# Masked self-attention, context attention and nested-width attention with layer norms

A Trainium2 kernel in raw Bass, and a series of changes to it. Each change is traced through the code, then its result is given.

The kernel runs sixteen batches through a software pipeline: in step t, stage P projects batch t, stage A runs the first attention on batch t - 1, stage B the second on batch t - 2, and stages C1 and C the third on batches t - 2 and t - 3. Each engine has its own block and executes `run` for every step, with fixed steps at both ends and a `Fori` loop between them. The tensor engine forms projections, scores and products in the PSUM banks `row_ps`, `col_ps`, `acc` and `misc`; the vector engine takes row maxima, divisions and layer-norm statistics; the scalar engine evacuates banks and applies exponentials. The gpsimd engine masks probabilities and takes inverse square roots, while sync and scalar issue the DMAs. Order between engines comes from counting semaphores raised with `.then_inc` and awaited with `wait_ge`, also where one engine must wait for its own earlier result.

## The inputs

The reference program's inputs, by name, type and shape:

~~~text
x: float32 [16, 256, 256]
ctx_1024: float32 [16, 256, 256]
L0_attn_w_qkv: float32 [768, 256]
L0_attn_w_out: float32 [256, 256]
L0_xattn_wq_w: float32 [256, 256]
L0_xattn_wq_b: float32 [256]
L0_xattn_wk_w: float32 [256, 256]
L0_xattn_wk_b: float32 [256]
L0_xattn_wv_w: float32 [256, 256]
L0_xattn_wv_b: float32 [256]
L0_ffn_router_prob: float32 [4, 512, 4]
L0_ffn_norm_w: float32 [256]
L0_ffn_norm_b: float32 [256]
L0_ffn_q_w: float32 [256, 256]
L0_ffn_q_b: float32 [256]
L0_ffn_k_w: float32 [256, 256]
L0_ffn_k_b: float32 [256]
L0_ffn_v_w: float32 [256, 256]
L0_ffn_v_b: float32 [256]
L0_ffn_o_w: float32 [256, 256]
L0_ffn_o_b: float32 [256]
~~~

## The kernel

This version passes the check below. Parts that the changes do not touch are left out, as marked.

~~~python
from contextlib import ExitStack
import concourse.bass as bass
from concourse import mybir
F32 = mybir.dt.float32
BF16 = mybir.dt.bfloat16
ALU = mybir.AluOpType
ACT = mybir.ActivationFunctionType
AX = mybir.AxisListType
NB, S, D = 16, 256, 256
P = 128
H1, D1 = 16, D // 16
H3, D3 = 8, D // 8
PREFIX = 16
EPS = 1e-5
NEG = -1.0e30
Q1_PARTS, K1_PARTS = (0, 0, 1, 1, 0, 2), (0, 1, 0, 1, 2, 0)
Q3_PARTS, K3_PARTS = ((0, 0, 1), (1, 0, 2)), ((0, 1, 0), (1, 2, 0))
MROW = 96
NESTED = ((128, 0, 0, 128), (64, 0, 128, 192), (32, 0, 192, 256), (128, 1, 0, 64))
NESTED_OUT = ((0, 128, 0, 0, 128), (0, 64, 0, 128, 256), (0, 64, 1, 0, 64), (64, 128, 1, 0, 32))
Q3_USED = (256, 192, 128, 128, 64, 64, 64, 64)
T3_BANKS = (((0, 0), (1, 256), (4, 448)), ((2, 0), (3, 128), (5, 256), (6, 320), (7, 384)))
T3_COLS = (512, 448)
LAG = {"P": 0, "A": 1, "B": 2, "C1": 2, "C": 3}
CONST_COLS = {}
# ... lines 26 to 30 left out
CONST_W = _at
def build(nc, xT, x, ctxT, consts, w1_qkvT, w1_oT, w2_qT, w2_kT, w2_vT, b2, bv2, w3_qT, w3_kT, w3_vT,
          w3_oT, b3, bv3, bo3, out):
    with ExitStack() as ctx:
        def sb(name, shape, dt=F32):
            return ctx.enter_context(nc.sbuf_tensor(name, shape, dt))
        def psum(name, shape):
            return ctx.enter_context(nc.psum_tensor(name, shape, F32))
        def sem(name):
            return ctx.enter_context(nc.semaphore(name))
        parts1_dram = nc.dram_tensor("parts1_dram", [6, D, S], BF16, kind="Internal").ap()
        parts3_dram = nc.dram_tensor("parts3_dram", [6, D, S], BF16, kind="Internal").ap()
# ... lines 43 to 51 left out
        CST = sb("CST", [P, CONST_W])
        ident = CST[:, CONST_COLS["ident"][0]:CONST_COLS["ident"][1]]
        identb = sb("identb", [P, P], BF16)
        MASKS = {"mask_q0": ("causal",) * 4, "mask_k0": ("bandT",) * 2}
        masks = {n: sb(n, [P, P * len(MASKS[n])], BF16) for n in MASKS}
        mask_last = CST[:, CONST_COLS["band"][0]:CONST_COLS["causal"][1]]
        ones_lo = CST[:, CONST_COLS["ones"][0]:CONST_COLS["ones"][0] + 32]
        ones_hi = CST[:, CONST_COLS["ones"][0] + 32:CONST_COLS["ones"][1]]
        ones32 = sb("ones32", [P, 32])
        minus_half = sb("minus_half", [P, 2])
        XT = sb("XT", [P, 2, S])
        XR = sb("XR", [P, 2, D])
        parts1 = sb("parts1", [P, 2, 3, 2, S], BF16)
        rest1 = sb("rest1", [P, 2, 2 * S])
        V1 = sb("V1", [P, 2, H1, 32])
        Q1, K1 = sb("Q1", [P, 2, H1, S], BF16), sb("K1", [P, 2, H1, S], BF16)
        nmax1 = sb("nmax1", [P, 2, H1])
        unused = sb("unused", [P, H1, S])
        nmaxp1 = sb("nmaxp1", [P, 2, 32], BF16)
        mrow1 = sb("mrow1", [P, S], BF16)
        PT1 = sb("PT1", [P, 2, 3, 512])
        rsum1 = sb("rsum1", [P, 2, S])
        OT1 = sb("OT1", [P, 2, S])
        Y1, X1 = sb("Y1", [P, 2, D]), sb("X1", [P, 2, D])
        CT = sb("CT", [P, 2, S])
        X1T, Q2, K2 = sb("X1T", [P, 2, S]), sb("Q2", [P, 2, S]), sb("K2", [P, 2, S])
        V2 = sb("V2", [P, 2, D])
        nmax2, bias2 = sb("nmax2", [P, 2]), sb("bias2", [P, 2])
        sum2, rsum2 = sb("sum2", [P, 2]), sb("rsum2", [P, 2])
        P2, PT2 = sb("P2", [P, 3, P]), sb("PT2", [P, 3, P])
        Y2, X2, Z2 = sb("Y2", [P, 2, D]), sb("X2", [P, 2, D]), sb("Z2", [P, 2, D])
        XN = sb("XN", [P, 2, S])
        parts3 = sb("parts3", [P, 2, 3, 2, S], BF16)
        rest3 = sb("rest3", [P, 2, 2 * S])
        V3 = sb("V3", [P, 2, D])
        Q3, K3 = sb("Q3", [P, 2, H3, S], BF16), sb("K3", [P, 2, H3, S], BF16)
        nmax3 = sb("nmax3", [P, 2, H3])
        nmaxp3 = sb("nmaxp3", [P, 2, 32], BF16)
        mrow3 = sb("mrow3", [P, S], BF16)
        PT3 = sb("PT3", [P, 2, 2, 512])
        rsum3 = sb("rsum3", [P, 2, S])
        OT3 = sb("OT3", [P, 2, S])
        Y3, OUT = sb("Y3", [P, 2, D]), sb("OUT", [P, 2, D])
        stats = sb("stats", [P, 4, 2, 6])
        mv = sb("mv", [P, 4, 2, 2])
        vare = sb("vare", [P, 4, 2])
        rstd = sb("rstd", [P, 4, 2])
        nmean, shift = sb("nmean", [P, 4, 2]), sb("shift", [P, 4, 2])
        fence, pool_fence = sb("fence", [P, 16]), sb("pool_fence", [P, 12])
        row_ps = psum("row_ps", [P, 2, 512])
        col_ps = psum("col_ps", [P, 2, 512])
        acc = psum("acc", [P, 2, 2, S])
        misc = psum("misc", [P, 2, 512])
        w1_in, consts_in, weights_in, weights3_in = (
            sem(n) for n in ("w1_in", "consts_in", "weights_in", "weights3_in"))
        xT_in, x_in, ctxT_in = sem("xT_in"), sem("x_in"), sem("ctxT_in")
        q_out1, k_out1, q_out3, k_out3 = (sem(n) for n in ("q_out1", "k_out1", "q_out3", "k_out3"))
        stacks1_in, stacks3_in = sem("stacks1_in"), sem("stacks3_in")
        out_stored = sem("out_stored")
        const_ready, pool_ready = sem("const_ready"), sem("pool_ready")
        proj1, scores1, mrows1, scoresT1, pv1, attn1 = (
            sem(n) for n in ("proj1", "scores1", "mrows1", "scoresT1", "pv1", "attn1"))
        proj2, attn2 = sem("proj2"), sem("attn2")
        proj3, scores3, mrows3, scoresT3, pv3, attn3 = (
# ... lines 116 to 131 left out
        FILLS = {"A2_0": ("r0", "A", max1, N_SC1, N_SC1 - 1), "A2_1": ("r1", "A", max1, N_SC1, N_SC1),
# ... lines 133 to 143 left out
        BANKS = {"m0": misc[:, 0, :], "m1": misc[:, 1, :], "r0": row_ps[:, 0, :], "r1": row_ps[:, 1, :]}
        def bank_of(fill):
            return BANKS[FILLS[fill][0]]
        def fixed(t):
            return type(t) is int
        def on(stage, t):
            return not fixed(t) or 0 <= t - LAG[stage] < NB
        def wait(eng, s, n):
            if not fixed(n) or n > 0:
                eng.wait_ge(s, n)
# ... lines 154 to 167 left out
        def steps(eng, run):
            for t in range(4):
                run(t, t % 2)
            with eng.Fori(4, NB - 1, 2) as t:
                run(t, 0)
                run(t + 1, 1)
            for t in range(NB, NB + LAG["C"]):
                run(t, t % 2)
        def wait_weights(eng, t):
            if fixed(t) and t == 1:
                eng.wait_ge(weights_in, 16 * 6)
            if fixed(t) and t == 2:
                eng.wait_ge(weights3_in, 16 * 10)
        block = ctx.enter_context(nc.Block())
        @block.sync
        def _(sp):
            n = 0
            def load(dst, src, landed):
                sp.dma_start(dst, src).then_inc(landed, 16)
            def load_weights(pairs, landed):
                for dst, src in pairs:
                    load(dst[:], src.rearrange("(k p) o -> p k o", p=P), landed)
# ... lines 190 to 195 left out
            def load_weights3():
                load_weights(((W3q, w3_qT), (W3k, w3_kT), (W3v, w3_vT), (W3o, w3_oT)), weights3_in)
                load(B3[:], b3, weights3_in)
                load(B3v[:], bv3.partition_broadcast(P), weights3_in)
                sp.wait_ge(pool_ready, 8)
                for r0, r1, tile, f0, f1 in NESTED_OUT:
                    load(B3o[r0:r1, tile, f0:f1], bo3[f0:f1].partition_broadcast(r1 - r0), weights3_in)
            def run(t, odd):
                p, a, b, c1, c = (t - LAG[x] for x in ("P", "A", "B", "C1", "C"))
                def count(n):
                    return n if fixed(n) else sp.snap(n)
                def bounce_out(scratch, parts, i, wrote):
                    sp.dma_start(scratch[3 * i:3 * i + 3].rearrange("s (m p) t -> p s m t", p=P),
                                 parts[:, i, :, :, :]).then_inc(wrote, 16)
                def stack(dst, scratch, which, width, landed):
                    for r, part in enumerate(which):
                        sp.dma_start(dst[width * r:width * r + width, :, :], scratch[part].rearrange(
                            "(h d) t -> d h t", d=width)).then_inc(landed, 16)
                if on("A", t):
                    wait(sp, ln1, count((a - 1) * N_LN1 + 2))
                    sp.dma_start(XR[:], x[:, bass.ds(count(a * 2), 2), :]).then_inc(x_in, 16)
                if on("P", t):
                    wait(sp, stacks1_in, count(192 * p))
                    sp.wait_ge(low1, count(2 * p + 1))
                    bounce_out(parts1_dram, parts1, 0, q_out1)
                    sp.wait_ge(low1, count(2 * p + 2))
                    bounce_out(parts1_dram, parts1, 1, k_out1)
                    sp.wait_ge(q_out1, count(16 * p + 16))
                    stack(Q1[:, odd], parts1_dram, Q1_PARTS, D1, stacks1_in)
                    sp.wait_ge(k_out1, count(16 * p + 16))
                    stack(K1[:, odd], parts1_dram, [3 + x for x in K1_PARTS], D1, stacks1_in)
                if fixed(t) and t == 0:
                    load_weights3()
                if on("A", t):
                    wait(sp, proj2, count(5 * a))
                    sp.dma_start(CT[:], ctxT[:, :, bass.ds(count(a * S), S)]).then_inc(ctxT_in, 16)
                if on("C1", t):
                    wait(sp, pv3, count(c1))
                if on("C", t):
                    sp.wait_ge(out_ready, count(2 * c + 2))
                    sp.dma_start(out[:, bass.ds(count(c * 2), 2), :], OUT[:]).then_inc(out_stored, 16)
                if on("C1", t):
                    sp.wait_ge(low3, count(2 * c1 + 1))
                    bounce_out(parts3_dram, parts3, 0, q_out3)
                    sp.wait_ge(low3, count(2 * c1 + 2))
                    bounce_out(parts3_dram, parts3, 1, k_out3)
                    sp.wait_ge(q_out3, count(16 * c1 + 16))
                    for j in range(2):
                        stack(Q3[:, j, :, :], parts3_dram, Q3_PARTS[j], D3, stacks3_in)
                    sp.wait_ge(k_out3, count(16 * c1 + 16))
                    for j in range(2):
                        stack(K3[:, j, :, :], parts3_dram, [3 + x for x in K3_PARTS[j]], D3, stacks3_in)
            steps(sp, run)
            sp.wait_ge(out_stored, 16 * NB)
        @block.gpsimd
        def _(pool):
            for zeroed in (V1, XN, OT3, nmax3, nmaxp3, B3o):
                nc.gpsimd.memset(zeroed[:], 0.0).then_inc(pool_ready, 1)
            nc.gpsimd.memset(ones32[:], 1.0).then_inc(pool_ready, 1)
            nc.gpsimd.memset(minus_half[:], -0.5).then_inc(pool_ready, 1)
            pool.wait_ge(pool_ready, 8)
            def select(t, j):
                a = t - LAG["A"]
                g, f = j // 3, j % 3
                pool.wait_ge(exp1, N_T1 * a + j + 1)
                nc.gpsimd.tensor_tensor(pool_fence[:, j:j + 1], minus_half[:, 0:1], minus_half[:, 0:1], ALU.add)
                p = PT1[:, g % 2, f, :]
                if f < 2:
                    p = p.rearrange("p (u w q) -> p u w q", u=2, w=2)[:, :, 0, :]
                else:
                    p = p.rearrange("p (u q) -> p u q", u=4)
                nc.gpsimd.affine_select(p, p, [[0, 2 if f < 2 else 4], [1, P]], ALU.is_ge, fill_zero, base=0,
                                        channel_multiplier=-1).then_inc(select1, 1)
            fill_zero = pool.to_reg(0.0)
            def low_part(rest, parts, mid, low, i, n):
                pool.wait_ge(mid, n)
                nc.gpsimd.tensor_tensor(parts[:, i, 2, :, :].rearrange("p m t -> p (m t)"), rest[:, i, :],
                                        parts[:, i, 1, :, :].rearrange("p m t -> p (m t)"),
                                        ALU.subtract).then_inc(low, 1)
            def root(i, ready, n, seq):
                pool.wait_ge(ready, n)
                nc.gpsimd.tensor_tensor(rstd[:, i, :], vare[:, i, :], minus_half[:], ALU.pow)\
                    .then_inc(rstd_ready[i], 1)
                pool.wait_ge(rstd_ready[i], 2 * seq + 1)
                nc.gpsimd.tensor_tensor(shift[:, i, :], nmean[:, i, :], rstd[:, i, :], ALU.mult)\
                    .then_inc(rstd_ready[i], 1)
            def run(t, odd):
                wait_weights(pool, t)
                p, a, b, c1, c = (t - LAG[x] for x in ("P", "A", "B", "C1", "C"))
                if on("B", t):
                    root(0, ln1, N_LN1 * b + N_LN1, b)
                if on("P", t):
                    for i in range(2):
                        low_part(rest1, parts1, mid1, low1, i, 2 * p + i + 1)
                for j in range(N_T1):
                    if on("A", t):
                        select(t, j)
                    if on("B", t) and j == 1:
                        root(1, ln2, N_LN2 * b + N_LN2, b)
                    if on("B", t) and j == 5:
                        root(2, ln2b, N_LN2B * b + N_LN2B, b)
                    if on("C", t) and j == 8:
                        root(3, ln3, N_LN3 * c + N_LN3, c)
                if on("C1", t):
                    for i in range(2):
                        low_part(rest3, parts3, mid3, low3, i, 2 * c1 + i + 1)
                if on("C1", t):
                    pool.wait_ge(x2_ready, 2 * c1 + 2)
                    if on("C", t):
                        pool.wait_ge(out_ready, 2 * c + 2)
                    nc.gpsimd.tensor_tensor(Y3[:], X2[:], B3o[:], ALU.add).then_inc(y3_ready, 1)
                    pool.wait_ge(y3_ready, 2 * c1 + 1)
                    nc.gpsimd.tensor_tensor(Y3[:], Y3[:], X2[:], ALU.add).then_inc(y3_ready, 1)
            steps(pool, run)
        @block.scalar
        def _(act):
            def mid_part(rest, parts, evac, n, mid, i):
                act.wait_ge(evac, n)
                nc.scalar.activation(parts[:, i, 1, :, :].rearrange("p m t -> p (m t)"), rest[:, i, :],
                                     ACT.Copy).then_inc(mid, 1)
            def norm_end(i, y, dst, seq, ready):
                act.wait_ge(rstd_ready[i], 2 * seq + 2)
                for q in range(2):
                    nc.scalar.activation(dst[:, q, :], y[:, q, :], ACT.Identity, bias=shift[:, i, q:q + 1],
                                         scale=rstd[:, i, q:q + 1]).then_inc(ready, 1)
            def biased(dst, i, fill):
                for m in range(2):
                    nc.scalar.activation(dst[:, m, :], bank_of(fill)[:, m * S:m * S + S],
                                         ACT.Identity, bias=B2[:, i, m:m + 1]).then_inc(act2, 1)
            def high_part(t, i, fill):
                act.wait_ge(proj1, 3 * t + 1 + i)
                nc.scalar.activation(parts1[:, i, 0, :, :].rearrange("p m t -> p (m t)"), bank_of(fill),
                                     ACT.Copy).then_inc(high1, 1)
            def run(t, odd):
                wait_weights(act, t)
                b = t - LAG["B"]
                if on("P", t) and not (fixed(t) and t == 0):
                    act.wait_ge(proj1, 3 * t)
                    act.dma_start(XT[:], xT[:, :, bass.ds(t * S, S)]).then_inc(xT_in, 16)
                if on("B", t):
                    act.wait_ge(proj2, 5 * b + 1)
                    biased(K2, 1, "K2")
                    norm_end(0, Y1, X1, b, x1_ready)
                    act.wait_ge(proj2, 5 * b + 2)
                    nc.scalar.activation(X1T[:].rearrange("p m t -> p (m t)"), bank_of("X1T"),
                                         ACT.Copy).then_inc(act2, 1)
                    act.wait_ge(proj2, 5 * b + 3)
                    biased(Q2, 0, "Q2")
                if on("P", t):
                    high_part(t, 0, "Pq")
                    mid_part(rest1, parts1, evac1, N_EV1 * t + 1, mid1, 0)
                if on("B", t):
                    act.wait_ge(max2, 3 * b + 3)
                    for q, (lo, hi) in enumerate(((0, 128), (128, 384))):
                        nc.scalar.activation(P2[:].rearrange("p c k -> p (c k)")[:, lo:hi],
# ... lines 351 to 356 left out
                if on("B", t):
                    act.wait_ge(attn2, 2 * b + 1)
                    nc.scalar.activation(PT2[:].rearrange("p c k -> p (c k)"), bank_of("PT2")[:, 0:384],
                                         ACT.Copy).then_inc(pT2, 1)
                if on("C", t):
                    c = t - LAG["C"]
                    for j in range(N_T3):
                        act.wait_ge(scoresT3, N_T3 * c + j + 1)
                        n = T3_COLS[j % 2]
                        nc.scalar.activation(PT3[:, j // 2, j % 2, 0:n], col_ps[:, j % 2, 0:n], ACT.Exp,
                                             scale=1.0 / 16.0).then_inc(exp3, 1)
                a, c = t - LAG["A"], t - LAG["C"]
                for j in range(N_T1):
                    if on("A", t):
                        act.wait_ge(scoresT1, N_T1 * a + j + 1)
                        if j % 3 == 0:
                            wait(act, pv1, 4 * a - 1 + j // 3)
                        nc.scalar.activation(PT1[:, (j // 3) % 2, j % 3, :], col_ps[:, j % 2, :], ACT.Exp,
                                             scale=0.25).then_inc(exp1, 1)
# ... lines 376 to 379 left out
                    if on("C", t) and j == 9:
                        wait(act, out_stored, 16 * c)
                        norm_end(3, Y3, OUT, c, out_ready)
                if on("C1", t):
                    c = t - LAG["C1"]
                    act.wait_ge(proj3, 4 * c + 1)
                    for rows, k, t0, t1 in NESTED:
                        nc.scalar.activation(XN[0:rows, k, t0:t1], bank_of("Z")[0:rows, k * S + t0:k * S + t1],
                                             ACT.Identity, bias=B3[0:rows, 1, k:k + 1],
                                             scale=B3[0:rows, 0, k:k + 1]).then_inc(xn_ready, 1)
                if on("P", t):
                    act.wait_ge(proj1, 3 * t + 3)
                    if on("A", t):
                        act.wait_ge(pv1, 4 * a + 4)
                    elif fixed(t) and t == 0:
                        act.wait_ge(pool_ready, 1)
                    v = bank_of("Pv").rearrange("p (kg w u d) -> p kg w u d", kg=4, w=2, u=4)
                    dst = V1[:].rearrange("p k (g w u) e -> p (k g) w u e", g=2, w=2)
# ... lines 398 to 400 left out
                if on("C1", t):
                    for i in range(2):
                        act.wait_ge(proj3, 4 * c + 2 + i)
                        for m in range(2):
                            nc.scalar.activation(parts3[:, i, 0, m, :], bank_of(("C1q", "C1k")[i])[:, m * S:m * S + S],
# ... lines 406 to 409 left out
        def _(dve):
            dve.wait_ge(consts_in, 16)
            cst = lambda n, lo=0, hi=P: CST[lo:hi, CONST_COLS[n][0]:CONST_COLS[n][1]]
            nc.vector.tensor_copy(identb[:], ident).then_inc(const_ready, 1)
            for i in range(2):
                nc.vector.tensor_copy(K1[MROW:P, i, :, :], cst("pick1", MROW, P).unsqueeze(2).broadcast_to([32, H1, S]))\
                    .then_inc(const_ready, 1)
            nc.vector.tensor_copy(K3[MROW:P, 0, :, :], cst("pick3", MROW, P).unsqueeze(2).broadcast_to([32, H3, S]))\
                .then_inc(const_ready, 1)
            for n, blocks in MASKS.items():
                for i, block_mask in enumerate(blocks):
                    nc.vector.tensor_copy(masks[n][:, i * P:i * P + P], cst(block_mask)).then_inc(const_ready, 1)
            def norm(i, y, s, base, n):
                for q in range(2):
                    nc.vector.bn_stats(stats[:, i, q, :], y[:, q, :]).then_inc(s, 1)
                dve.wait_ge(s, base + n + 2)
                nc.vector.memset(fence[:, N_SC1 + i:N_SC1 + i + 1], 0.0)
                for q in range(2):
                    nc.vector.bn_aggr(mv[:, i, q, :], stats[:, i, q, :]).then_inc(s, 1)
                dve.wait_ge(s, base + n + 4)
                nc.vector.tensor_scalar(vare[:, i, :], mv[:, i, :, 1], EPS, None, ALU.add).then_inc(s, 1)
                nc.vector.tensor_scalar(nmean[:, i, :], mv[:, i, :, 0], -1.0, None, ALU.mult).then_inc(s, 1)
            def split_max(nmax, nmaxp, heads, maxes, n_max, split, base):
                dve.wait_ge(maxes, n_max)
                nc.vector.tensor_copy(nmaxp[:, :, 0:heads], nmax[:]).then_inc(split, 1)
                dve.wait_ge(split, base + 1)
                nc.vector.tensor_tensor(nmaxp[:, :, heads:2 * heads], nmax[:], nmaxp[:, :, 0:heads],
                                        ALU.subtract).then_inc(split, 1)
            def copy_max(mrow, fill, ready, n, copied):
                dve.wait_ge(ready, n)
                nc.vector.tensor_copy(mrow[MROW:P, :], bank_of(fill)[MROW:P, :].bitcast(BF16)[:, 0:S])\
                    .then_inc(copied, 1)
            def spread_max(mrow, dst, heads, copied, n):
                dve.wait_ge(copied, n)
                nc.vector.tensor_copy(dst, mrow[MROW:P, :].unsqueeze(1).broadcast_to([32, heads, S]))\
                    .then_inc(copied, 1)
            def row_maxima(j, heads, dst, scores, n, done):
                dve.wait_ge(scores, n)
                nc.vector.tensor_reduce(dst, row_ps[:, j % 2, :].rearrange("p (h k) -> p h k", h=heads),
                                        AX.X, ALU.max, negate=True).then_inc(done, 1)
            def masked_maxima(j, nmax, scores, n):
                dve.wait_ge(scores, n)
                nc.vector.memset(fence[:, j:j + 1], 0.0)
                for u in range(2):
                    h = 2 * (j - 4) + u
                    last = nc.vector.tensor_tensor_reduce(
                        unused[:, h, :], row_ps[:, j % 2, u * S:u * S + S], mask_last[:], -1.0, 3.0e38,
                        ALU.add, ALU.min, nmax[:, 1, h:h + 1])
                last.then_inc(max1, 1)
            def rest1_of(t, i, fill):
                dve.wait_ge(high1, 2 * t + i + 1)
                nc.vector.tensor_tensor(rest1[:, i, :], bank_of(fill), parts1[:, i, 0, :, :].rearrange(
                    "p m t -> p (m t)"), ALU.subtract).then_inc(evac1, 1)
            def rest3_of(c1, i, fill):
                dve.wait_ge(high3, 4 * c1 + 2 * i + 2)
                for m in range(2):
                    nc.vector.scalar_tensor_tensor(
                        out=rest3[:, i, m * S:m * S + S], in0=bank_of(fill)[:, m * S:m * S + S],
                        scalar=B3[:, 2 + i, m:m + 1], in1=parts3[:, i, 0, m, :],
                        op0=ALU.add, op1=ALU.subtract).then_inc(evac3, 1)
            def add_row(dst, fill, row, done):
                nc.vector.tensor_tensor(dst[:], bank_of(fill).rearrange("p (m f) -> p m f", m=2),
                                        row[:].unsqueeze(1).broadcast_to([P, 2, D]), ALU.add).then_inc(done, 1)
            def divide1(a, half):
                dve.wait_ge(pv1, 4 * a + 2 * half + 2)
                nc.vector.reciprocal(rsum1[:, half, :], acc[:, half, 1, :]).then_inc(norm1, 1)
                dve.wait_ge(norm1, 4 * a + 2 * half + 1)
                nc.vector.tensor_tensor(OT1[:, half, :], acc[:, half, 0, :], rsum1[:, half, :],
                                        ALU.mult).then_inc(norm1, 1)
            def run(t, odd):
# ... lines 480 to 502 left out
                if on("B", t):
                    dve.wait_ge(proj2, 5 * b + 4)
                    for q, (lo, hi) in enumerate(((0, 128), (128, 384))):
                        nc.vector.tensor_reduce(nmax2[:, q:q + 1], bank_of("S2")[:, lo:hi], AX.X, ALU.max,
                                                negate=True).then_inc(max2, 1)
                    dve.wait_ge(max2, 3 * b + 2)
                    nc.vector.tensor_scalar(bias2[:], nmax2[:], 1.0 / 16.0, None, ALU.mult).then_inc(max2, 1)
                if on("C", t):
                    copy_max(mrow3, "mT3", mrows3, c + 1, mcopy3)
# ... lines 512 to 519 left out
                if on("B", t):
                    dve.wait_ge(act2, N_ACT2 * b + 7)
                    nc.vector.reciprocal(rsum2[:], sum2[:]).then_inc(rec2, 1)
                    dve.wait_ge(rec2, b + 1)
                    dve.wait_ge(attn2, 2 * b + 2)
                    dve.wait_ge(x1_ready, 2 * b + 2)
                    for q in range(2):
                        nc.vector.scalar_tensor_tensor(out=Y2[:, q, :], in0=bank_of("Y2")[:, q * D:q * D + D],
                                                       scalar=rsum2[:, q:q + 1], in1=X1[:, q, :],
                                                       op0=ALU.mult, op1=ALU.add).then_inc(ln2, 1)
                    dve.wait_ge(ln2, N_LN2 * b + 2)
                    norm(1, Y2, ln2, N_LN2 * b, 2)
                if on("C", t):
                    dve.wait_ge(pv3, c + 1)
                    for rows, k, t0, t1 in NESTED:
                        nc.vector.reciprocal(rsum3[0:rows, k, t0:t1], acc[0:rows, k, 1, t0:t1]).then_inc(norm3, 1)
                    dve.wait_ge(norm3, 8 * c + 4)
                    for rows, k, t0, t1 in NESTED:
# ... lines 538 to 542 left out
                if on("C", t):
                    dve.wait_ge(attn3, c + 1)
                    dve.wait_ge(y3_ready, 2 * c + 2)
                    for r0, r1, tile, f0, f1 in NESTED_OUT:
                        nc.vector.tensor_tensor(Y3[r0:r1, tile, f0:f1], bank_of("C4")[r0:r1, tile * D + f0:tile * D + f1],
                                                Y3[r0:r1, tile, f0:f1], ALU.add).then_inc(ln3, 1)
                    dve.wait_ge(ln3, N_LN3 * c + 4)
                    norm(3, Y3, ln3, N_LN3 * c, 4)
                if on("A", t):
# ... lines 552 to 558 left out
                if on("A", t):
                    dve.wait_ge(attn1, a + 1)
                    dve.wait_ge(x_in, 16 * a + 16)
                    for q in range(2):
                        nc.vector.tensor_tensor(Y1[:, q, :], bank_of("A4")[:, q * D:q * D + D], XR[:, q, :],
                                                ALU.add).then_inc(ln1, 1)
                if on("C1", t):
                    dve.wait_ge(proj3, 4 * c1 + 4)
# ... lines 567 to 569 left out
        def _(pe):
            mm = nc.tensor.matmul
            def tokens_by_feature(fill, w, xt, i, cols=S):
                m, k = i // 2, i % 2
                n = S if k == 0 else cols
                return mm(bank_of(fill)[:, m * S:m * S + n], w[:, k, m * P:m * P + P], xt[:, k, 0:n],
                          start=(k == 0), stop=(k == 1), skip_group_check=True)
            def features_by_token(fill, w, xt):
                for q in range(2):
                    for k in range(2):
                        last = mm(bank_of(fill)[:, q * D:q * D + D], xt[:, k, q * P:q * P + P], w[:, k, 0:D],
                                  start=(k == 0), stop=(k == 1))
                return last
            def turn(fill, src):
                for k in range(2):
                    for q in range(2):
                        last = nc.tensor.transpose(bank_of(fill)[:, k * S + q * P:k * S + q * P + P],
                                                   src[:, q, k * P:k * P + P], ident)
                return last
            def project(t, fill, ready, n, w, xt, i, done):
                if i == 0:
                    pe.wait_ge(ready, n)
                    bank_free(pe, t, fill)
                last = tokens_by_feature(fill, w, xt, i)
                if i == 3:
                    last.then_inc(done, 1)
            def Z(t):
                c = t - LAG["C1"]
                pe.wait_ge(z2_ready, 2 * c + 2)
                bank_free(pe, t, "Z")
                turn("Z", Z2).then_inc(proj3, 1)
            def C1_qk(t):
                c = t - LAG["C1"]
                pe.wait_ge(xn_ready, 4 * c + 4)
                for fill, w in (("C1q", W3q), ("C1k", W3k)):
                    bank_free(pe, t, fill)
                    for i in range(4):
                        last = tokens_by_feature(fill, w, XN, i, P)
                    last.then_inc(proj3, 1)
            def C1_v(t):
                bank_free(pe, t, "C1v")
                bank = bank_of("C1v")
                mm(bank[:, 0:D], XN[:, 0, 0:P], W3v[:, 0, :], start=True, stop=False)
                mm(bank[:, 0:D], XN[:, 1, 0:P], W3v[:, 1, :], start=False, stop=True)
                mm(bank[:, D:2 * D], XN[:, 0, P:S], W3v[:, 0, :], start=True, stop=True).then_inc(proj3, 1)
# ... lines 615 to 635 left out
            def C2_scores(t, j):
# ... lines 637 to 644 left out
                for u in range(2):
                    for s in range(2):
                        last = mm(row_ps[:, j % 2, u * S:u * S + S], Q3[0:MROW, s, h0 + u, q * P:q * P + P],
                                  K3[0:MROW, s, h0 + u, :], start=(s == 0), stop=(s == 1))
                last.then_inc(scores3, 1)
            def turn_max(t, stage, fill, split, nmaxp, ready):
                bank_free(pe, t, fill)
                pe.wait_ge(split, 2 * (t - LAG[stage]) + 2)
                rows = bank_of(fill)[MROW:P, :].bitcast(BF16)
                for q in range(2):
                    last = nc.tensor.transpose(rows[:, q * P:q * P + P], nmaxp[:, q, :], identb[:])
                last.then_inc(ready, 1)
            def turn_X1(t):
                pe.wait_ge(x1_ready, 2 * (t - LAG["B"]) + 2)
                bank_free(pe, t, "X1T")
                turn("X1T", X1).then_inc(proj2, 1)
            def S2(t):
# ... lines 662 to 669 left out
                for k in range(2):
                    last = mm(bank[:, P:P + S], Q2[:, k, P:S], K2[:, k, :], start=False, stop=(k == 1),
                              skip_group_check=True)
                last.then_inc(proj2, 1)
            def V2_projection(t):
                bank_free(pe, t, "V2")
                features_by_token("V2", W2v, CT).then_inc(proj2, 1)
            def turn_P2(t):
                pe.wait_ge(act2, N_ACT2 * (t - LAG["B"]) + 7)
                bank_free(pe, t, "PT2")
                for i in range(3):
                    last = nc.tensor.transpose(bank_of("PT2")[:, i * P:i * P + P], P2[:, i, :], ident)
                last.then_inc(attn2, 1)
            def Y2_product(t):
                b = t - LAG["B"]
# ... lines 685 to 689 left out
                mm(bank[:, D:2 * D], PT2[:, 1, :], V2[:, 0, :], start=True, stop=False)
                mm(bank[:, D:2 * D], PT2[:, 2, :], V2[:, 1, :], start=False, stop=True).then_inc(attn2, 1)
            def C3_scores(t, j):
                c = t - LAG["C"]
# ... lines 694 to 697 left out
                elif fixed(c):
                    pe.wait_ge(exp1, N_T1 * min(t - LAG["A"], NB))
                    wait(pe, exp3, N_T3 * c)
                else:
                    pe.wait_ge(exp1, N_T1 * (t - LAG["A"]))
                keys = slice((j // 2) * P, (j // 2) * P + P)
                for h, col in T3_BANKS[j % 2]:
                    n = Q3_USED[h]
                    for s, rows_used in ((0, P), (1, MROW)):
                        last = mm(col_ps[:, j % 2, col:col + n], K3[0:rows_used, s, h, keys],
                                  Q3[0:rows_used, s, h, 0:n], start=(s == 0), stop=(s == 1))
                last.then_inc(scoresT3, 1)
            def C3_products(t):
                c = t - LAG["C"]
# ... lines 712 to 717 left out
                for k in range(2):
                    pe.wait_ge(exp3, N_T3 * c + 2 * k + 2)
                    for half in range(2):
                        for i in range(2):
                            for u in range(4):
# ... lines 723 to 726 left out
                                last = mm(acc[32 * u:32 * u + 32, half, i, 0:n], w, PT3[:, k, f, col:col + n],
                                          start=(k == 0 and i == 0), stop=(k == 1), skip_group_check=True)
                last.then_inc(pv3, 1)
            def A3_scores(t, g, f, q1, k1):
                a = t - LAG["A"]
                j = 3 * g + f
                bank = col_ps[:, j % 2, :]
                if j == 0:
                    pe.wait_ge(mcopy1, 2 * a + 2)
                if j >= 2:
                    pe.wait_ge(exp1, N_T1 * a + j - 1)
                else:
                    if not fixed(t) or t >= LAG["C"]:
                        pe.wait_ge(exp3, N_T3 * (t - LAG["C"] + 1))
                    if fixed(a):
                        wait(pe, exp1, N_T1 * a)
                if f < 2:
                    for u in range(2):
                        h = 4 * g + 2 * f + u
                        mm(bank[:, u * S:u * S + S], k1[:, h, 0:P], q1[:, h, :], start=(u == 0), stop=False,
                           skip_group_check=True)
                    last = mm(bank.rearrange("p (u w q) -> p u w q", u=2, w=2)[:, :, 1, :], identb[:],
                              masks["mask_k0"][:].rearrange("p (u q) -> p u q", u=2), start=False, stop=True,
                              skip_group_check=True)
                else:
                    for u in range(4):
                        h = 4 * g + u
                        last = mm(bank[:, u * P:u * P + P], k1[:, h, P:S], q1[:, h, P:S], start=True, stop=True)
                last.then_inc(scoresT1, 1)
            def A3_products(t, g, f):
                a = t - LAG["A"]
                p = PT1[:, g % 2, :, :]
                even = g % 2 == 0
                ones = ones_lo if even else ones_hi
                bank = acc[:, g // 2, :, :]
                if g == 0 and f == 0:
                    pe.wait_ge(v1_ready, 2 * a + 2)
                    if not fixed(t) or t >= LAG["C"]:
                        pe.wait_ge(norm3, 8 * (t - LAG["C"] + 1))
                    if fixed(a):
                        wait(pe, norm1, 4 * a)
                if f < 2:
                    pe.wait_ge(select1, N_T1 * a + 3 * g + 2)
                    for u in range(4):
                        w = V1[:, 0, 4 * g + u, :] if f == 0 else ones
                        mm(bank[32 * u:32 * u + 32, f, :], w, p[:, u // 2, (u % 2) * S:(u % 2) * S + S],
                           start=(even and f == 0), stop=False, skip_group_check=True)
                else:
                    pe.wait_ge(select1, N_T1 * a + 3 * g + 3)
                    for i in range(2):
                        for u in range(4):
                            w = V1[:, 1, 4 * g + u, :] if i == 0 else ones
                            last = mm(bank[32 * u:32 * u + 32, i, P:S], w, p[:, 2, u * P:u * P + P],
                                      start=False, stop=not even, skip_group_check=True)
                    last.then_inc(pv1, 1)
            def P_v(t):
                bank_free(pe, t, "Pv")
                features_by_token("Pv", W1[:, :, 2 * D:3 * D], XT).then_inc(proj1, 1)
            def A4(t):
                pe.wait_ge(norm1, 4 * (t - LAG["A"]) + 4)
                bank_free(pe, t, "A4")
                features_by_token("A4", W1o, OT1).then_inc(attn1, 1)
            def C4(t):
                pe.wait_ge(norm3, 8 * (t - LAG["C"]) + 8)
                bank_free(pe, t, "C4")
                bank = bank_of("C4")
                mm(bank[:, 0:D], OT3[:, 0, 0:P], W3o[:, 0, :], start=True, stop=False)
                mm(bank[:, 0:D], OT3[:, 1, 0:P], W3o[:, 1, :], start=False, stop=True)
                mm(bank[:, D:D + P], OT3[:, 0, P:S], W3o[:, 0, 0:P], start=True, stop=True).then_inc(attn3, 1)
            def run(t, odd):
                b = t - LAG["B"]
                wait_weights(pe, t)
                if fixed(t) and t == 1:
                    pe.wait_ge(const_ready, 10)
                    pe.wait_ge(pool_ready, 8)
                q1, k1 = Q1[:, 1 - odd], K1[:, 1 - odd]
                for j in range(N_SC1):
                    if on("A", t):
                        A2_scores(t, j, q1, k1)
                    if on("B", t):
                        if j < 4:
                            project(t, "K2", ctxT_in, 16 * b + 16, W2k, CT, j, proj2)
                        elif j == 6:
                            turn_X1(t)
                        elif j >= 8:
                            project(t, "Q2", act2, N_ACT2 * b + 3, W2q, X1T, j - 8, proj2)
                for j in range(N_SC3):
                    if on("C", t):
                        C2_scores(t, j)
                    if on("P", t) and j < 4:
                        project(t, "Pq", xT_in, 16 * t + 16, W1[:, :, 0:D], XT, j, proj1)
                if on("B", t):
                    S2(t)
                if on("A", t):
                    turn_max(t, "A", "mT1", msplit1, nmaxp1, mrows1)
                if on("P", t):
                    for i in range(4):
                        project(t, "Pk", xT_in, 16 * t + 16, W1[:, :, D:2 * D], XT, i, proj1)
                if on("C", t):
                    turn_max(t, "C", "mT3", msplit3, nmaxp3, mrows3)
                if on("B", t):
                    V2_projection(t)
                    turn_P2(t)
                for j in range(N_T3):
                    if on("C", t):
                        C3_scores(t, j)
                    if on("B", t) and j == 1:
                        Y2_product(t)
                if on("C", t):
                    C3_products(t)
                for g in range(5):
                    for f in range(3):
                        if on("A", t) and g < 4:
                            A3_scores(t, g, f, q1, k1)
                        if on("P", t) and (g, f) == (0, 1):
                            P_v(t)
                        if on("C", t) and (g, f) == (2, 0):
                            C4(t)
                        if on("C1", t) and (g, f) == (4, 0):
                            Z(t)
                        if on("A", t) and g > 0:
                            A3_products(t, g - 1, f)
                if on("C1", t):
                    C1_qk(t)
                if on("A", t):
                    A4(t)
                if on("C1", t):
                    C1_v(t)
# ... lines 855 to 859 left out
    def put(name, a, rows=slice(None)):
        c[rows, CONST_COLS[name][0]:CONST_COLS[name][1]] = a
# ... lines 862 to 878 left out
def kernel(**inputs):
# ... lines 880 to 884 left out
    def by_feature(a):
        return a.reshape(NB * S, 2, P).transpose(2, 1, 0)
    def by_token(a):
        return a.reshape(NB * 2, P, D).transpose(1, 0, 2)
    def halves(*vs):
        return np.stack([v.reshape(2, P) for v in vs]).transpose(2, 0, 1)
# ... lines 891 to 903 left out
    args = [nc.dram_tensor(f"in_{k}", v.shape, mybir.dt.from_np(v.dtype), kind="ExternalInput").ap()
            for k, v in arrays.items()]
    out = nc.dram_tensor("out", (P, NB * 2, D), F32, kind="ExternalOutput").ap()
# ... lines 907 to 911 left out
~~~

## The check

Each version is built for the chip and then run in the instruction-level simulator with its race detector on. The run must end, and the outputs must be finite and agree with the reference within bounds. A version can fail by a data race (a PSUM bank conflict among them), a semaphore race, a deadlock, NaN or inf, wrong values, a read of memory that it has not written, or a refusal by the build. The simulator fills memory that was never written with NaN and refuses most reads of bytes that still belong to an earlier tile.

## Change 1, to the kernel above

~~~diff
--- before.py
+++ after.py
@@ -66,7 +66,7 @@
         V1 = sb("V1", [P, 2, H1, 32])
         Q1, K1 = sb("Q1", [P, 2, H1, S], BF16), sb("K1", [P, 2, H1, S], BF16)
         nmax1 = sb("nmax1", [P, 2, H1])
-        unused = sb("unused", [P, H1, S])
+        unused = sb("unused", [P, S])
         nmaxp1 = sb("nmaxp1", [P, 2, 32], BF16)
         mrow1 = sb("mrow1", [P, S], BF16)
         PT1 = sb("PT1", [P, 2, 3, 512])
@@ -97,7 +97,7 @@
         vare = sb("vare", [P, 4, 2])
         rstd = sb("rstd", [P, 4, 2])
         nmean, shift = sb("nmean", [P, 4, 2]), sb("shift", [P, 4, 2])
-        fence, pool_fence = sb("fence", [P, 16]), sb("pool_fence", [P, 12])
+        fence, pool_fence = sb("fence", [P, 1]), sb("pool_fence", [P, 1])
         row_ps = psum("row_ps", [P, 2, 512])
         col_ps = psum("col_ps", [P, 2, 512])
         acc = psum("acc", [P, 2, 2, S])
@@ -258,7 +258,7 @@
                 a = t - LAG["A"]
                 g, f = j // 3, j % 3
                 pool.wait_ge(exp1, N_T1 * a + j + 1)
-                nc.gpsimd.tensor_tensor(pool_fence[:, j:j + 1], minus_half[:, 0:1], minus_half[:, 0:1], ALU.add)
+                nc.gpsimd.memset(pool_fence[:], 0.0)
                 p = PT1[:, g % 2, f, :]
                 if f < 2:
                     p = p.rearrange("p (u w q) -> p u w q", u=2, w=2)[:, :, 0, :]
@@ -423,7 +423,7 @@
                 for q in range(2):
                     nc.vector.bn_stats(stats[:, i, q, :], y[:, q, :]).then_inc(s, 1)
                 dve.wait_ge(s, base + n + 2)
-                nc.vector.memset(fence[:, N_SC1 + i:N_SC1 + i + 1], 0.0)
+                nc.vector.memset(fence[:], 0.0)
                 for q in range(2):
                     nc.vector.bn_aggr(mv[:, i, q, :], stats[:, i, q, :]).then_inc(s, 1)
                 dve.wait_ge(s, base + n + 4)
@@ -449,11 +449,11 @@
                                         AX.X, ALU.max, negate=True).then_inc(done, 1)
             def masked_maxima(j, nmax, scores, n):
                 dve.wait_ge(scores, n)
-                nc.vector.memset(fence[:, j:j + 1], 0.0)
+                nc.vector.memset(fence[:], 0.0)
                 for u in range(2):
                     h = 2 * (j - 4) + u
                     last = nc.vector.tensor_tensor_reduce(
-                        unused[:, h, :], row_ps[:, j % 2, u * S:u * S + S], mask_last[:], -1.0, 3.0e38,
+                        unused[:], row_ps[:, j % 2, u * S:u * S + S], mask_last[:], -1.0, 3.0e38,
                         ALU.add, ALU.min, nmax[:, 1, h:h + 1])
                 last.then_inc(max1, 1)
             def rest1_of(t, i, fill):
@@ -741,13 +741,12 @@
                     if fixed(a):
                         wait(pe, exp1, N_T1 * a)
                 if f < 2:
+                    mm(bank.rearrange("p (u w q) -> p u w q", u=2, w=2)[:, :, 1, :], identb[:],
+                       masks["mask_k0"][:].rearrange("p (u q) -> p u q", u=2), start=True, stop=False)
                     for u in range(2):
                         h = 4 * g + 2 * f + u
-                        mm(bank[:, u * S:u * S + S], k1[:, h, 0:P], q1[:, h, :], start=(u == 0), stop=False,
-                           skip_group_check=True)
-                    last = mm(bank.rearrange("p (u w q) -> p u w q", u=2, w=2)[:, :, 1, :], identb[:],
-                              masks["mask_k0"][:].rearrange("p (u q) -> p u q", u=2), start=False, stop=True,
-                              skip_group_check=True)
+                        last = mm(bank[:, u * S:u * S + S], k1[:, h, 0:P], q1[:, h, :], start=False, stop=(u == 1),
+                                  skip_group_check=True)
                 else:
                     for u in range(4):
                         h = 4 * g + u
~~~

The change shrinks `unused`, `fence` and `pool_fence` to one shared region each, makes the `pool_fence` write in `select` a memset, and in `A3_scores` issues the `mask_k0` matmul first with the start flag. Two things are to be checked: whether successive writes to each shared buffer are ordered, and whether the `k1`/`q1` products add on the mask's columns and overwrite the others.

One call of `masked_maxima` issues two `tensor_tensor_reduce` instructions, u = 0 and u = 1, back to back on the vector queue. With `unused[:]` both write the same 256 columns. The only wait stands ahead of both, and the only increment, `last.then_inc(max1, 1)`, is on the second. The Trainium skill, page "VectorE: DVE Perf Modes", calls the drain between two vector instructions a start-to-start gap and not a data fence, so the second write is unordered against the first. The kept minima go to separate columns `nmax[:, 1, h:h + 1]`, and no printed line reads `unused`; the fault is the unordered pair of writes itself.

`fence[:]` across `masked_maxima` calls and `pool_fence[:]` across `select` calls repeat the fault, but later: the two reduces share the first call, and `select` waits for `exp1`.

In `A3_scores` the mask matmul clears the bank's written bits and sets columns 128–255 and 384–511, so the products add there and overwrite the rest. But the version already races on `unused`.

Verdict: it fails with a data race.

Result: the version failed with a data race.

~~~text
RaceCondition: Single-core race (core 0)
WRITE(unused) without proper synchronization with prior op WRITE(unused) which is DVE instruction #18, but this WRITE is only synchronized with DVE instructions through #15.
Prior Instruction I-1722 : DVE TENSOR_TENSOR_REDUCE_ADD_MIN out=[dt.float32@unused_set:[[256, 128], [1, 256]], dt.float32@nmax1_set+16:[[32, 128], [1, 1]]] in=[dt.float32@row_ps_set:[[1024, 128], [1, 256]], dt.float32@CST_set+128:[[600, 128], [1, 256]], 300000000000000000000000000000000000000, -1] isa_opcode=174 verify=True op_name=TENSOR_TENSOR_REDUCE_ADD_MIN rd1_en=True subdim=0 shape=CustomDveShape.TTSS imm2=0.0 row=1 perf_max=0 stateful=False 
[cut]
~~~

## Change 2, to the kernel above

~~~diff
--- before.py
+++ after.py
@@ -741,13 +741,13 @@
                     if fixed(a):
                         wait(pe, exp1, N_T1 * a)
                 if f < 2:
+                    mm(bank.rearrange("p (u w q) -> p u w q", u=2, w=2)[:, :, 1, :], identb[:],
+                       masks["mask_k0"][:].rearrange("p (u q) -> p u q", u=2), start=True, stop=False,
+                       skip_group_check=True)
                     for u in range(2):
                         h = 4 * g + 2 * f + u
-                        mm(bank[:, u * S:u * S + S], k1[:, h, 0:P], q1[:, h, :], start=(u == 0), stop=False,
-                           skip_group_check=True)
-                    last = mm(bank.rearrange("p (u w q) -> p u w q", u=2, w=2)[:, :, 1, :], identb[:],
-                              masks["mask_k0"][:].rearrange("p (u q) -> p u q", u=2), start=False, stop=True,
-                              skip_group_check=True)
+                        last = mm(bank[:, u * S:u * S + S], k1[:, h, 0:P], q1[:, h, :], start=False, stop=True,
+                                  skip_group_check=True)
                 else:
                     for u in range(4):
                         h = 4 * g + u
~~~

The change moves the `mask_k0` matmul in `A3_scores` ahead of the two `k1`/`q1` products, gives it the start flag, and ends the bank with the products. Two things are to be checked: whether each product adds on the columns the mask wrote and overwrites the rest of the bank, and whether the `scoresT1` increment on the last product covers all three matmuls.

The mask matmul writes w = 1 of the bank viewed as u, w, q: columns 128–255 and 384–511, on 128 partitions. The Trainium skill, page "PSUM — Partial Sum Buffer", says that a starting matmul clears the written bits of its whole 2 KiB bank on the quadrants it writes, and that a later one without start adds where a bit is set and overwrites where it is clear. Product u covers columns 256u to 256u + 255 with `start=False`. Its lower 128 columns are clear and get overwritten; its upper 128 hold the mask and get the sum. The two products share no column, and `stop=True` changes no bit.

Matmuls complete in program order, and `last` is the u = 1 product, issued third, so its `scoresT1` increment covers all three. The scalar engine reads these scores only behind `act.wait_ge(scoresT1, N_T1 * a + j + 1)`. For j >= 2, `pe.wait_ge(exp1, N_T1 * a + j - 1)` stands ahead of the mask matmul, so bank `j % 2` was read out before its bits are cleared; for j < 2 the waits are unchanged and also stand ahead of it.

Verdict: it passes the check.

Result: the version passed the check.

## Change 3, on top of change 2

~~~diff
--- before.py
+++ after.py
@@ -423,7 +423,7 @@
                 for q in range(2):
                     nc.vector.bn_stats(stats[:, i, q, :], y[:, q, :]).then_inc(s, 1)
                 dve.wait_ge(s, base + n + 2)
-                nc.vector.memset(fence[:, N_SC1 + i:N_SC1 + i + 1], 0.0)
+                nc.vector.memset(fence[:], 0.0)
                 for q in range(2):
                     nc.vector.bn_aggr(mv[:, i, q, :], stats[:, i, q, :]).then_inc(s, 1)
                 dve.wait_ge(s, base + n + 4)
~~~

The change makes the memset in `norm` write all sixteen columns of `fence` instead of the one column kept for that call. Two things are to be checked: whether the memset still stands between the wait on `s` and the `bn_aggr` reads of `stats`, and whether each write to `fence` from `norm` and `masked_maxima` is ordered against earlier writes to the same columns.

In `norm`, `dve.wait_ge(s, base + n + 2)` passes only when both `bn_stats` have raised `s`. For `norm(1, Y2, ln2, N_LN2 * b, 2)` that is base + 4: two increments from the `Y2` writes and two from `bn_stats`. The memset follows this wait, and the two `bn_aggr` follow the memset. It carries no `.then_inc`, so its width alters no count, and the reads of `stats` remain behind the wait.

The wider write now overlaps the columns of `masked_maxima` and of the other `norm` calls. The Trainium skill, page "PSUM — Partial Sum Buffer", states that the vector queue is strict FIFO. Every earlier `fence` write was queued ahead of these `bn_stats`, so the wait on them puts those writes before the memset. Afterwards, `dve.wait_ge(s, base + n + 4)` needs both `bn_aggr`, which are queued behind the memset, so any later `fence` write comes after it. Within a batch `masked_maxima` itself writes eight different columns, j = 4 to 11, and needs no order among its own writes; their order from batch to batch does not depend on the width of the memset in `norm`.

Verdict: it passes the check.

Result: the version passed the check.

## Change 4, on top of change 2

~~~diff
--- before.py
+++ after.py
@@ -449,7 +449,6 @@
                                         AX.X, ALU.max, negate=True).then_inc(done, 1)
             def masked_maxima(j, nmax, scores, n):
                 dve.wait_ge(scores, n)
-                nc.vector.memset(fence[:, j:j + 1], 0.0)
                 for u in range(2):
                     h = 2 * (j - 4) + u
                     last = nc.vector.tensor_tensor_reduce(
~~~

The change removes the one-column `fence` memset that stood in `masked_maxima` between the wait on `scores` and the first `tensor_tensor_reduce`. Two things are to be checked: whether the wait alone orders the reads of `row_ps` after the matmuls that fill it, and whether the writes to `unused` and `nmax` stay ordered after the previous batch's accesses without the memset.

`dve.wait_ge(scores, n)` now stands directly ahead of the first `tensor_tensor_reduce`. The vector queue is strict FIFO, so the wait holds back both reduces of the call, and with them both reads of `row_ps[:, j % 2, u * S:u * S + S]`. The memset read nothing, wrote only `fence[:, j:j + 1]` and carried no `.then_inc`, so every semaphore keeps its count.

Within a batch, `h = 2 * (j - 4) + u` takes the values 0 to 15 for j = 4 to 11. The sixteen reduces therefore write sixteen slots of `unused` and sixteen columns of `nmax`, and a slot returns only in the next batch. Before that, `split_max` waits for the maxima, reads `nmax` in two instructions and raises `split` after each. On the tensor queue, `turn_max(t, "A", "mT1", msplit1, nmaxp1, mrows1)` waits for 2a + 2, so both reads have finished. The next batch's `A2_scores(t, j, q1, k1)` matmuls are queued behind it and complete in program order. The wait on `scores` for that batch thus already covers the earlier writes and reads.

Verdict: it passes the check.

Result: the version passed the check.

## Change 5, on top of change 2

~~~diff
--- before.py
+++ after.py
@@ -258,7 +258,6 @@
                 a = t - LAG["A"]
                 g, f = j // 3, j % 3
                 pool.wait_ge(exp1, N_T1 * a + j + 1)
-                nc.gpsimd.tensor_tensor(pool_fence[:, j:j + 1], minus_half[:, 0:1], minus_half[:, 0:1], ALU.add)
                 p = PT1[:, g % 2, f, :]
                 if f < 2:
                     p = p.rearrange("p (u w q) -> p u w q", u=2, w=2)[:, :, 0, :]
~~~

The change removes the `pool_fence` addition that stood in `select` between the wait on `exp1` and the `affine_select` on `PT1`. Two things are to be checked: whether the wait alone orders the in-place `affine_select` after the scalar engine's write of that `PT1` slot, and whether no other instruction depends on the contents of `pool_fence` or on the place its write held.

Scalar activation j writes `PT1[:, (j // 3) % 2, j % 3, :]` and raises `exp1` by one, twelve times a batch. `select` sets `g, f = j // 3, j % 3` and works on `PT1[:, g % 2, f, :]`, the same slot, behind `pool.wait_ge(exp1, N_T1 * a + j + 1)`. The increment is attached to the activation itself, and the scalar queue is strict FIFO, so this count means that activation j has finished. The gpsimd queue is strict FIFO too, so the wait now holds the `affine_select` itself. The scalar engine rewrites a slot only after `wait(act, pv1, 4 * a - 1 + j // 3)`, and the products that raise `pv1` wait for `select1` at `N_T1 * a + 3 * g + 3`.

The removed addition read `minus_half`, wrote `pool_fence[:, j:j + 1]` and carried no `.then_inc`, so no count changes. `select1` is raised by `affine_select`. The other gpsimd helpers, `root` and `low_part`, take their operands from `vare`, `nmean`, `rstd`, `minus_half`, `rest` and `parts`, each behind its own wait. Nothing there used the fence.

Verdict: it passes the check.

Result: the version passed the check.
